# A change to a kernel

A Trainium2 kernel in raw Bass for eight cores. Each change is traced through the code before it is run; then its result is given, and at the end why.

## The inputs

From the reference program:

~~~python
kernel_name = 'mk_seq_postln_d1_jaxref_1024_683f3a'
def setup_inputs(seed: int = 0):
    np.random.seed(seed)
    _w = jnp.asarray
    def _L0_attn_setup():
        import jax, jax.numpy as jnp
        import numpy as np
        DIM = 1024
        NUM_HEADS = 16
        NUM_KV_HEADS = 2
        HEAD_DIM = DIM // NUM_HEADS
        REPEATS = NUM_HEADS // NUM_KV_HEADS
        WINDOW = 256
        HALF = WINDOW // 2
        BATCH, SEQ = (2, 2048)
        key = jax.random.key(seed)
        ks = jax.random.split(key, 9)
        sc = 1.0 / np.sqrt(DIM)
        return {'x': jax.random.normal(ks[0], (BATCH, SEQ, DIM), jnp.float32), 'Wq': jax.random.normal(ks[1], (DIM, NUM_HEADS * HEAD_DIM), jnp.float32) * sc, 'bq': jax.random.normal(ks[2], (NUM_HEADS * HEAD_DIM,), jnp.float32) * 0.01, 'Wk': jax.random.normal(ks[3], (DIM, NUM_KV_HEADS * HEAD_DIM), jnp.float32) * sc, 'bk': jax.random.normal(ks[4], (NUM_KV_HEADS * HEAD_DIM,), jnp.float32) * 0.01, 'Wv': jax.random.normal(ks[5], (DIM, NUM_KV_HEADS * HEAD_DIM), jnp.float32) * sc, 'bv': jax.random.normal(ks[6], (NUM_KV_HEADS * HEAD_DIM,), jnp.float32) * 0.01, 'Wo': jax.random.normal(ks[7], (DIM, DIM), jnp.float32) * sc, 'bo': jax.random.normal(ks[8], (DIM,), jnp.float32) * 0.01}
    _L0_attn_in = _L0_attn_setup()
    def _L0_ffn_setup():
        import jax, jax.numpy as jnp
        import numpy as np
        DIM = 1024
        def _reference_tuple_inner(x, W_r, W_k, W_v, mu_r, mu_k):
            B, T, C = x.shape
            x_prev = jnp.concatenate([jnp.zeros((B, 1, C), x.dtype), x[:, :-1, :]], axis=1)
            xr = mu_r * x + (1.0 - mu_r) * x_prev
            xk = mu_k * x + (1.0 - mu_k) * x_prev
            r = jax.nn.sigmoid(jnp.einsum('btc,dc->btd', xr, W_r))
            k = jnp.einsum('btc,dc->btd', xk, W_k)
            k_act = jnp.square(jax.nn.relu(k))
            out = r * jnp.einsum('btc,dc->btd', k_act, W_v)
            new_state = x[:, -1, :]
            return (out, new_state)
        key = jax.random.key(seed)
        ks = jax.random.split(key, 6)
        B, T, C = (8, 2048, DIM)
        x = jax.random.normal(ks[0], (B, T, C), dtype=jnp.float32)
        s = 1.0 / np.sqrt(C)
        W_r = jax.random.uniform(ks[1], (C, C), jnp.float32, -s, s)
        W_k = jax.random.uniform(ks[2], (C, C), jnp.float32, -s, s)
        W_v = jax.random.uniform(ks[3], (C, C), jnp.float32, -s, s)
        mu_r = jax.random.uniform(ks[4], (C,), jnp.float32)
        mu_k = jax.random.uniform(ks[5], (C,), jnp.float32)
        return {'x': x, 'W_r': W_r, 'W_k': W_k, 'W_v': W_v, 'mu_r': mu_r, 'mu_k': mu_k}
    _L0_ffn_in = _L0_ffn_setup()
    _d = {
        "L0_attn_x": _L0_attn_in["x"],
        "L0_attn_Wq": _L0_attn_in["Wq"],
        "L0_attn_bq": _L0_attn_in["bq"],
        "L0_attn_Wk": _L0_attn_in["Wk"],
        "L0_attn_bk": _L0_attn_in["bk"],
        "L0_attn_Wv": _L0_attn_in["Wv"],
        "L0_attn_bv": _L0_attn_in["bv"],
        "L0_attn_Wo": _L0_attn_in["Wo"],
        "L0_attn_bo": _L0_attn_in["bo"],
        "L0_ffn_W_r": _L0_ffn_in["W_r"],
        "L0_ffn_W_k": _L0_ffn_in["W_k"],
        "L0_ffn_W_v": _L0_ffn_in["W_v"],
        "L0_ffn_mu_r": _L0_ffn_in["mu_r"],
        "L0_ffn_mu_k": _L0_ffn_in["mu_k"],
    }
    _x0 = _d["L0_attn_x"]
    _d["L0_attn_x"] = jax.random.normal(jax.random.fold_in(jax.random.key(seed), 1), (4, 4096, 1024), dtype=_x0.dtype)
    del _x0
    return _d
~~~

## The kernel

This version passes the check below.

~~~python
import numpy as np
import concourse.bass as bass
import concourse.mybir as mybir
from concourse.bass_utils import run_bass_kernel_spmd
from contextlib import ExitStack
F32 = mybir.dt.float32
BF16 = mybir.dt.bfloat16
AF = mybir.ActivationFunctionType
ALU = mybir.AluOpType
D = 1024
KC = 8
B_ = 4
S = 4096
T = 2048
NT = 17
NB = 33
NKEY = 19
XC = 192 + T + 128
NP = 4 * NB
NH = 8
F0 = 62
FP = 13
NSLOT = F0 + FP * NH + 6
BIG = 1.0e30
XW = (512, 512, 512, 512, 320)
QLO = (128, 0, 0, 0, 0)
QHI = (512, 512, 512, 512, 192)
GSLOT = (None, 8, 24, 36, 48)
BT = 18
def plan_units():
    units, slot_units = [], {n: [] for n in range(-1, NSLOT)}
    def put(n, u):
        slot_units[n].append(len(units))
        units.append(u)
    put(-1, ("K", 0, 0))
    for dc in range(3):
        put(-1, ("q", 0, dc))
    todo = {0: [("q", 0, 3), ("q", 0, 4)], 1: [("q", 0, 5), ("q", 0, 6)], 2: [("q", 0, 7), ("V", 0, 0)]}
    todo.update({3: [("W", 0, 0)], 4: [("W", 0, 1)]})
    for g in range(1, 5):
        free = [n for n in range(GSLOT[g], NSLOT) if n not in (15, 16, 18, 19)]
        us = [("K", g, 0), ("V", g, 0), ("W", g, 0), ("W", g, 1)] + [("q", g, dc) for dc in range(8)]
        todo.update({n: [u] for n, u in zip(free, us)})
    ffn = [("k", j) for j in range(4)] + [(a, t, nh) for a in "rv" for t in range(2) for nh in range(2)]
    for n in range(NSLOT):
        for u in todo.get(n, ()):
            put(n, u)
        tau, i = divmod(n - 10, 8)
        if 1 <= tau < NT and i in (0, 1):
            put(n, ("o", tau, i))
        if n in (15, 16):
            put(n, ("o", 0, n - 15))
        b, i = divmod(n - 2, 4)
        if 0 <= b < BT and n > 2:
            if n == 3:
                put(n, ("T", 0, 0))
            put(n, ("Tt"[i % 2], b, i // 2))
        h, f = divmod(n - F0, FP)
        if 0 <= h < NH and f < 12:
            u = ffn[f]
            put(n, ("k", h, u[1]) if u[0] == "k" else (u[0], 2 * h + u[1], u[2]))
    return units, slot_units
UNITS, SLOT = plan_units()
INDEX = {u: k for k, u in enumerate(UNITS)}
def plan_rows():
    used, sq1, y, sq2, fin = set(), [], [], [], []
    def place(n):
        while n in used and n < NP:
            n += 1
        used.add(n)
        return n
    tau = r = 0
    while tau < NT or r < 2 * NH:
        first = 17 if tau == 0 else 8 * tau + 12
        second = F0 + FP * (r // 2) + 11 + 2 * (r % 2)
        if r == 2 * NH or (tau < NT and first <= second):
            sq1.append(place(first))
            y.append(place(sq1[-1] + 2))
            tau += 1
        else:
            sq2.append(place(second))
            fin.append(place(sq2[-1] + 2))
            r += 1
    return sq1, y, sq2, fin
SQ1, YOUT, SQ2, FIN = plan_rows()
BY_ACT = "KVqkrT"
ACT_COUNT, DVE_COUNT = [], []
for _u in UNITS:
    ACT_COUNT.append((ACT_COUNT[-1] if ACT_COUNT else 0) + (_u[0] in BY_ACT))
    DVE_COUNT.append((DVE_COUNT[-1] if DVE_COUNT else 0) + (_u[0] not in BY_ACT))
def build_nc():
    nc = bass.Bass("TRN2", target_bir_lowering=False)
    st = ExitStack()
    def dram(name, shape, kind="ExternalInput"):
        return nc.dram_tensor(name, shape, F32, kind=kind)
    def sb(name, shape, dt=BF16):
        return st.enter_context(nc.sbuf_tensor(name, shape, dt))
    def sem(name):
        return st.enter_context(nc.semaphore(name))
    xt_in = [dram("xt%d" % g, [4, 128, 2, XW[g]]) for g in range(5)]
    xres = dram("xres", [NT * 128, D])
    wq_in = dram("wq", [4, 128, KC, 256])
    wk_in = dram("wk", [128, KC, 128])
    wv_in = dram("wv", [128, KC, 128])
    wo_in = dram("wo", [KC, 128, D])
    wr_in = dram("wr", [KC, 128, D])
    wkf_in = dram("wkf", [KC, 128, D])
    wvf_in = dram("wvf", [KC, 128, D])
    cols_in = dram("cols", [128, 32])
    bo_in = dram("bo", [128, D])
    mask_in = dram("mask", [128, 2, 64])
    ident_in = dram("ident", [128, 256])
    out = dram("out", [T, D], "ExternalOutput")
    bufx = sb("bufx", [128, 2, KC, 512])
    bufq = sb("bufq", [128, KC, D])
    w16k = sb("w16k", [128, KC, 128])
    w16v = sb("w16v", [128, KC, 128])
    w16o = sb("w16o", [128, KC, D])
    w16r = sb("w16r", [128, KC, D])
    w16kf = sb("w16kf", [128, KC, D])
    w16vf = sb("w16vf", [128, KC, D])
    qy = sb("qy", [128, NT, 8, 128])
    k16 = sb("k16", [128, XC])
    vt = sb("vt", [128, 64 + XC + 64])
    v16 = sb("v16", [128, 2, NKEY, 128])
    p16 = sb("p16", [128, 2, 2, 2, 2, 320])
    pt = sb("pt", [128, 2, 2, 2, 5, 128])
    ao = sb("ao", [128, 2, 8, 128])
    zx = sb("zx", [128, 2, D], F32)
    yT = sb("yT", [128, 2, KC, 272])
    zb = sb("zb", [128, 2, D], F32)
    junk = sb("junk", [128, D])
    mask = sb("mask_s", [128, 2, 64])
    ident = sb("ident_s", [128, 256])
    cols = sb("cols_s", [128, 32], F32)
    bkm = sb("bkm", [128, 4], F32)
    nmax = sb("nmax", [128, 4, 2], F32)
    sall = sb("sall", [128, 2, 8], F32)
    rall = sb("rall", [128, 2, 8], F32)
    st1 = sb("st1", [128, 2, 12], F32)
    st2 = sb("st2", [128, 2, 12], F32)
    mhalf = sb("mhalf", [128, 1], F32)
    psc = st.enter_context(nc.psum_tensor("psc", [128, 4, 512], F32))
    po = st.enter_context(nc.psum_tensor("po", [128, 512], F32))
    pm = st.enter_context(nc.psum_tensor("pm", [128, 3, 512], F32))
    pm16 = pm[:, :, :].bitcast(BF16)
    xt = bufx
    krelu = vt[:, 0:1024].rearrange("p (a b) -> p a b", b=512)
    wq = [bufq[:, 2 * j:2 * j + 2, :].rearrange("p a (b c) -> p (a b) c", c=256) for j in range(4)]
    rows64, eye = ident[:, 0:128], ident[:, 128:256]
    qb = qy[:, :, :, :].rearrange("p t a b -> p (t a b)").rearrange("p (s a b) -> p s a b", a=8, b=64)
    xr = [bufx[:, 1 - h, 0:4, :].rearrange("p a (b c) -> p (a b) c", c=256) for h in range(2)]
    xk = [bufx[:, 1 - h, 4:8, :].rearrange("p a (b c) -> p (a b) c", c=256) for h in range(2)]
    kact = [bufq[:, 2 * h:2 * h + 2, :].rearrange("p a (b c) -> p (a b) c", c=256) for h in range(2)]
    th = [bufq[:, 4 + 2 * h:6 + 2 * h, :].bitcast(F32).rearrange("p a b -> p (a b)") for h in range(2)]
    bq_s, bk_s, bv_s = cols[:, 0:8], cols[:, 8:9], cols[:, 9:10]
    m_lo, m_hi = cols[:, 10:11], cols[:, 11:12]
    mur_s, muk_s = cols[:, 12:20], cols[:, 20:28]
    d_cols, d_mask, d_ident = sem("d_cols"), sem("d_mask"), sem("d_ident")
    d_bo = [sem("d_bo%d" % j) for j in range(2)]
    d_wk, d_wv, d_wo = sem("d_wk"), sem("d_wv"), sem("d_wo")
    d_wr, d_wkf, d_wvf = sem("d_wr"), sem("d_wkf"), sem("d_wvf")
    d_wq = [sem("d_wq%d" % j) for j in range(4)]
    d_xt = [sem("d_xt%d" % g) for g in range(5)]
    d_xres = [sem("d_xres%d" % j) for j in range(2)]
    d_out = [sem("d_out%d" % j) for j in range(2)]
    d_pt = [[sem("d_pt%d%d" % (r, j)) for j in range(2)] for r in range(2)]
    d_yT = [sem("d_yT%d" % j) for j in range(2)]
    s_qk, s_mm, s_av, s_lo = sem("s_qk"), sem("s_mm"), sem("s_av"), sem("s_lo")
    s_cst, s_mx, s_rc, s_nm = sem("s_cst"), sem("s_mx"), sem("s_rc"), sem("s_nm")
    s_ed, s_z2, s_pc, s_d, s_mix = sem("s_ed"), sem("s_z2"), sem("s_pc"), sem("s_d"), sem("s_mix")
    s_ka = sem("s_ka")
    s_ex, s_ea, s_ao, s_sq1 = sem("s_ex"), sem("s_ea"), sem("s_ao"), sem("s_sq1")
    s_y, s_sq2, s_o = sem("s_y"), sem("s_sq2"), sem("s_o")
    s_p, s_ln1, s_ln2 = sem("s_p"), sem("s_ln1"), sem("s_ln2")
    def key_group(b):
        return min((64 * b + 319) // 512, 4)
    def value_group(b):
        return min((b // 2 + 2 + b % 2) // 4, 4)
    def tensor(e):
        def qk(n):
            b, j = divmod(n, 4)
            if j == 0:
                e.wait_ge(s_ea, ACT_COUNT[INDEX[("K", key_group(b), 0)]])
            if b % 8 == 6 or b == 0:
                e.wait_ge(s_ea, ACT_COUNT[INDEX[("q", (b + 2) // 8, 2 * j + 1)]])
            if n >= 2:
                e.wait_ge(s_ex, n - 1)
            for g in range(2):
                e.matmul(psc[:, 2 * (n % 2) + g, 0:320],
                         qb[64 * g:64 * g + 64, b + 1, 2 * j:2 * j + 2, :],
                         k16[64 * g:64 * g + 64, 64 * b:64 * b + 320],
                         start=True, stop=False)
            for g in range(2):
                edges = psc[:, 2 * (n % 2) + g, 0:320].rearrange("p (c w) -> p c w", w=64)[:, 0:5:4, :]
                mm = e.matmul(edges, rows64[64 * g:64 * g + 64, :], mask[64 * g:64 * g + 64, :, :],
                              start=False, stop=True)
            mm.then_inc(s_qk, 1)
        def unit(u):
            kind, a, b = UNITS[u]
            bank = u % 3
            if u >= 3:
                if UNITS[u - 3][0] in BY_ACT:
                    e.wait_ge(s_ea, ACT_COUNT[u - 3])
                else:
                    e.wait_ge(s_ed, DVE_COUNT[u - 3])
            if kind in "Tt":
                g = "Tt".index(kind)
                if kind == "T":
                    e.wait_ge(s_nm, 2 * a + b + 1)
                src = p16[:, a % 2, b, g, :, :].rearrange("p s w -> p (s w)")
                for c in range(5):
                    mm = e.transpose(pm16[:, bank, 128 * c:128 * c + 128], src[:, 128 * c:128 * c + 128], eye)
            elif kind == "W":
                e.wait_ge(s_ea, ACT_COUNT[INDEX[("V", a, 0)]])
                if a == 0:
                    e.wait_ge(s_cst, 1)
                for c in range(-(-XW[a] // 128)):
                    lo = 512 * a + 64 - 64 * b + 128 * c
                    mm = e.transpose(pm16[:, bank, 128 * c:128 * c + 128], vt[:, lo:lo + 128], eye)
            elif kind in "KV":
                w, w_sem = (w16k, d_wk) if kind == "K" else (w16v, d_wv)
                if kind == "K":
                    e.wait_ge(d_xt[a], 64)
                if a == 0:
                    e.wait_ge(w_sem, 16)
                for kc in range(KC):
                    mm = e.matmul(pm[:, bank, 0:XW[a]], w[:, kc, :], xt[:, a % 2, kc, 0:XW[a]],
                                  start=(kc == 0), stop=(kc == KC - 1))
            elif kind == "q":
                if a == 0 and b % 2 == 0:
                    e.wait_ge(d_wq[b // 2], 16)
                for kc in range(KC):
                    mm = e.matmul(pm[:, bank, 0:QHI[a] - QLO[a]],
                                  wq[b // 2][:, kc, 128 * (b % 2):128 * (b % 2) + 128],
                                  xt[:, a % 2, kc, QLO[a]:QHI[a]],
                                  start=(kc == 0), stop=(kc == KC - 1))
            elif kind == "o":
                if b == 0:
                    e.wait_ge(s_ao, 2 * a + 1)
                if a == 0 and b == 0:
                    e.wait_ge(s_cst, 1)
                if a == 0 and b == 0:
                    e.wait_ge(d_wo, 128)
                for kc in range(KC):
                    mm = e.matmul(pm[:, bank, :], ao[:, a % 2, kc, :], w16o[:, kc, 512 * b:512 * b + 512],
                                  start=(kc == 0), stop=(kc == KC - 1))
            elif kind == "k":
                if b == 0:
                    e.wait_ge(s_mix, 8 * a + 8)
                if a == 0 and b == 0:
                    e.wait_ge(d_wkf, 128)
                for j in range(2):
                    dc = 2 * b + j
                    for kc in range(KC):
                        mm = e.matmul(pm[:, bank, 256 * j:256 * j + 256],
                                      w16kf[:, kc, 128 * dc:128 * dc + 128],
                                      xk[a % 2][:, kc, :],
                                      start=(kc == 0), stop=(kc == KC - 1))
            elif kind == "r":
                if a == 0 and b == 0:
                    e.wait_ge(d_wr, 128)
                for kc in range(KC):
                    mm = e.matmul(pm[:, bank, :],
                                  xr[(a // 2) % 2][:, kc, 128 * (a % 2):128 * (a % 2) + 128],
                                  w16r[:, kc, 512 * b:512 * b + 512],
                                  start=(kc == 0), stop=(kc == KC - 1))
            else:
                if a % 2 == 0 and b == 0:
                    e.wait_ge(s_ka, 4 * (a // 2) + 4)
                if a == 0 and b == 0:
                    e.wait_ge(d_wvf, 128)
                for kc in range(KC):
                    mm = e.matmul(pm[:, bank, :],
                                  kact[(a // 2) % 2][:, kc, 128 * (a % 2):128 * (a % 2) + 128],
                                  w16vf[:, kc, 512 * b:512 * b + 512],
                                  start=(kc == 0), stop=(kc == KC - 1))
            mm.then_inc(s_mm, 1)
        def av(b):
            r, k = b % 2, b // 2
            if b < BT:
                e.wait_ge(s_ea, ACT_COUNT[INDEX[("T", b, 1)]])
                e.wait_ge(s_ed, DVE_COUNT[INDEX[("t", b, 1)]])
            else:
                e.wait_ge(d_pt[r][0], 16 * ((b - BT) // 2 + 1))
                e.wait_ge(d_pt[r][1], 16 * ((b - BT) // 2 + 1))
            e.wait_ge(s_ed, DVE_COUNT[INDEX[("W", value_group(b), 1)]])
            if b >= 1:
                e.wait_ge(s_ao, b)
            even = [(0, 64, 2, k + r + 2), (0, 128, 0, k + r), (0, 128, 1, k + r + 1)]
            odd = [(0, 128, 3, k + 1), (0, 128, 4, k + 2), (64, 128, 2, k)]
            for kind, parts in enumerate((even, odd)):
                for m, (lo, hi, c, vc) in enumerate(parts):
                    if lo == 64:
                        e.wait_ge(s_lo, b + 1)
                    for g in range(2):
                        mm = e.matmul(po[64 * g:64 * g + 64, :].rearrange("p (s k q) -> p k s q", k=2, q=128)[:, kind, :, :],
                                      v16[lo:hi, (b + kind) % 2, vc, 64 * g:64 * g + 64],
                                      pt[lo:hi, r, :, g, c, :],
                                      start=(m == 0), stop=(m == 2),
                                      tile_position=(lo, 64 * g), skip_group_check=True)
                    if hi == 64:
                        mm.then_inc(s_lo, 1)
            mm.then_inc(s_av, 1)
        for u in SLOT[-1]:
            unit(u)
        e.wait_ge(d_mask, 16)
        e.wait_ge(d_ident, 16)
        qk(0)
        for n in range(NSLOT):
            if n < 3:
                for u in SLOT[n]:
                    unit(u)
            if n + 1 < NP:
                qk(n + 1)
            if n >= 3:
                for u in SLOT[n]:
                    unit(u)
            b, i = divmod(n - 7, 4)
            if 0 <= b < NB and i == 0:
                av(b)
    def scalar(e):
        e.add_instruction(mybir.InstLoadActFuncSet(
            name=nc.get_next_instruction_name(), act_func_set_id=0, ins=[], outs=[]))
        def exp_step(n):
            b, j = divmod(n, 4)
            e.wait_ge(s_mx, n + 1)
            if 2 <= b < BT + 2 and j % 2 == 0:
                e.wait_ge(s_mm, INDEX[("t", b - 2, j // 2)] + 1)
            if b >= BT + 2 and j % 2 == 0:
                e.wait_ge(d_pt[b % 2][j // 2], 16 * ((b - BT) // 2))
            for g in range(2):
                a = e.activation(p16[:, b % 2, j // 2, g, j % 2, :], psc[:, 2 * (n % 2) + g, 0:320], AF.Exp,
                                 bias=nmax[:, n % 4, g:g + 1],
                                 accum_out=sall[:, b % 2, 2 * j + g:2 * j + g + 1])
            a.then_inc(s_ex, 1)
        def evac(u):
            kind, a, b = UNITS[u]
            if kind not in BY_ACT:
                return
            src = pm[:, u % 3, :]
            e.wait_ge(s_mm, u + 1)
            if kind == "T":
                if a >= 2:
                    e.wait_ge(s_av, a - 1)
                e.activation(pt[:, a % 2, b, 0, :, :], pm16[:, u % 3, 0:640].rearrange("p (c q) -> p c q", q=128),
                             AF.Copy).then_inc(s_ea, 1)
            elif kind in "KV":
                if a == 0 and kind == "K":
                    e.wait_ge(s_cst, 1)
                if kind == "K":
                    dst = k16[:, 512 * a:512 * a + XW[a]]
                else:
                    dst = vt[:, 64 + 512 * a:64 + 512 * a + XW[a]]
                bias = bk_s if kind == "K" else bv_s
                edge = bkm[:, 0:2] if kind == "K" else bkm[:, 2:4]
                if a == 0:
                    e.activation(dst[:, 0:192], src[:, 0:192], AF.Identity, bias=edge[:, 0:1])
                    e.activation(dst[:, 192:512], src[:, 192:512], AF.Identity,
                                 bias=bias).then_inc(s_ea, 1)
                elif a == 4:
                    e.activation(dst[:, 0:192], src[:, 0:192], AF.Identity, bias=bias)
                    e.activation(dst[:, 192:320], src[:, 192:320], AF.Identity,
                                 bias=edge[:, 1:2]).then_inc(s_ea, 1)
                else:
                    e.activation(dst, src, AF.Identity, bias=bias).then_inc(s_ea, 1)
            elif kind == "q":
                w = QHI[a] - QLO[a]
                b0 = (512 * a + QLO[a] - 128) // 64
                e.activation(qb[:, b0 + 1:b0 + 1 + w // 64, b, :],
                             src[:, 0:w].rearrange("p (t c) -> p t c", c=64),
                             AF.Identity, bias=bq_s[:, b:b + 1]).then_inc(s_ea, 1)
            elif kind == "k":
                if a == 0 and b == 0:
                    e.wait_ge(s_mm, INDEX[("W", 1, 1)] + 1)
                if 4 * a + b >= 2:
                    e.wait_ge(s_ka, 4 * a + b - 1)
                e.activation(krelu[:, b % 2, :], src, AF.Relu).then_inc(s_ea, 1)
            else:
                if a >= 2 and b == 0:
                    e.wait_ge(s_ed, DVE_COUNT[INDEX[("v", a - 2, 1)]])
                e.activation(th[a % 2][:, 512 * b:512 * b + 512], src, AF.Tanh,
                             scale=0.5).then_inc(s_ea, 1)
        def ao_out(b):
            tau, half = divmod(b + 1, 2)
            e.wait_ge(s_av, b + 1)
            if tau >= 2 and half == 0:
                e.wait_ge(s_mm, INDEX[("o", tau - 2, 1)] + 1)
            e.activation(ao[:, tau % 2, :, 64 * half:64 * half + 64],
                         po[:, :].rearrange("p (a q) -> p a q", q=64), AF.Copy).then_inc(s_ao, 1)
        def square(u):
            kind, a, b = UNITS[u]
            if kind != "k":
                return
            e.wait_ge(s_ea, ACT_COUNT[u])
            if a >= 2 and b == 0:
                e.wait_ge(s_mm, INDEX[("v", 2 * (a - 2) + 1, 1)] + 1)
            e.activation(kact[a % 2][:, 2 * b:2 * b + 2, :],
                         krelu[:, b % 2, :].rearrange("p (a b) -> p a b", b=256),
                         AF.Square).then_inc(s_ka, 1)
        def squares_1(tau):
            before = sum(1 for m in SQ2 if m < SQ1[tau])
            e.wait_ge(s_ed, DVE_COUNT[INDEX[("o", tau, 1)]])
            if tau >= 1:
                e.wait_ge(s_sq1, tau)
            if before >= 1:
                e.wait_ge(s_sq2, before)
            if tau >= 2:
                e.wait_ge(s_ln1, tau - 1)
            e.activation(junk[:, :], zx[:, tau % 2, :], AF.Square,
                         accum_out=st1[:, tau % 2, 2:3]).then_inc(s_sq1, 1)
        def rows_y(tau):
            e.wait_ge(s_ln1, tau + 1)
            e.activation(qy[:, tau, :, :].rearrange("p a b -> p (a b)"), zx[:, tau % 2, :],
                         AF.Identity, scale=st1[:, tau % 2, 8:9],
                         bias=st1[:, tau % 2, 9:10]).then_inc(s_y, 1)
        def squares_2(r):
            before = sum(1 for m in SQ1 if m <= SQ2[r])
            e.wait_ge(s_z2, r + 1)
            e.wait_ge(s_sq1, before)
            if r >= 1:
                e.wait_ge(s_sq2, r)
            if r >= 2:
                e.wait_ge(s_ln2, r - 1)
            e.activation(junk[:, :], zb[:, r % 2, :], AF.Square,
                         accum_out=st2[:, r % 2, 2:3]).then_inc(s_sq2, 1)
        def rows_out(r):
            e.wait_ge(s_ln2, r + 1)
            e.activation(zb[:, r % 2, :], zb[:, r % 2, :], AF.Identity,
                         scale=st2[:, r % 2, 8:9], bias=st2[:, r % 2, 9:10]).then_inc(s_o, 1)
        for u in SLOT[-1]:
            evac(u)
        exp_step(0)
        for n in range(NSLOT):
            if n < 3:
                for u in SLOT[n]:
                    evac(u)
            if n + 1 < NP:
                exp_step(n + 1)
            for u in SLOT[n - 1]:
                square(u)
            b, i = divmod(n - 8, 4)
            if 0 <= b < NB and i == 0:
                ao_out(b)
            if n in SQ1:
                squares_1(SQ1.index(n))
            if n in YOUT:
                rows_y(YOUT.index(n))
            if n in SQ2:
                squares_2(SQ2.index(n))
            if n in FIN:
                rows_out(FIN.index(n))
            if n >= 3:
                for u in SLOT[n]:
                    evac(u)
    def vector(e):
        e.memset(vt[:, 0:64], 0.0)
        e.memset(vt[:, 64 + XC:128 + XC], 0.0)
        e.memset(ao[:, 0, :, 0:64], 0.0)
        e.memset(mhalf[:, :], -0.5)
        e.wait_ge(d_cols, 16)
        e.tensor_tensor(bkm[:, 0:1], bk_s, m_lo, ALU.mult)
        e.tensor_tensor(bkm[:, 1:2], bk_s, m_hi, ALU.mult)
        e.tensor_tensor(bkm[:, 2:3], bv_s, m_lo, ALU.mult)
        e.tensor_tensor(bkm[:, 3:4], bv_s, m_hi, ALU.mult).then_inc(s_cst, 1)
        def max_step(n):
            e.wait_ge(s_qk, n + 1)
            e.tensor_reduce(nmax[:, n % 4, :], psc[:, 2 * (n % 2):2 * (n % 2) + 2, 0:320],
                            mybir.AxisListType.X, ALU.max, negate=True).then_inc(s_mx, 1)
        def normalise(b, pair):
            e.wait_ge(s_ex, 4 * b + 2 * pair + 2)
            e.reciprocal(rall[:, b % 2, 4 * pair:4 * pair + 4],
                         sall[:, b % 2, 4 * pair:4 * pair + 4]).then_inc(s_rc, 1)
            e.wait_ge(s_rc, 2 * b + pair + 1)
            for j in range(2):
                for g in range(2):
                    part = p16[:, b % 2, pair, g, j, :]
                    r = 4 * pair + 2 * j + g
                    t = e.tensor_scalar(part, part, rall[:, b % 2, r:r + 1], None, ALU.mult)
            t.then_inc(s_nm, 1)
        def evac(u):
            kind, a, b = UNITS[u]
            if kind in BY_ACT:
                return
            src = pm[:, u % 3, :]
            e.wait_ge(s_mm, u + 1)
            if kind == "t":
                if a >= 2:
                    e.wait_ge(s_av, a - 1)
                e.tensor_copy(pt[:, a % 2, b, 1, :, :],
                              pm16[:, u % 3, 0:640].rearrange("p (c q) -> p c q", q=128)).then_inc(s_ed, 1)
            elif kind == "W":
                chunks = -(-XW[a] // 128)
                e.tensor_copy(v16[:, b, 4 * a:4 * a + chunks, :],
                              pm16[:, u % 3, 0:128 * chunks].rearrange("p (c q) -> p c q", q=128)).then_inc(s_ed, 1)
            elif kind == "o":
                z = zx[:, a % 2, 512 * b:512 * b + 512]
                if b == 0:
                    e.wait_ge(d_xres[a % 2], 16 * (a // 2 + 1))
                    if a >= 2:
                        e.wait_ge(s_ln1, a - 1)
                e.scalar_tensor_tensor(z, src, 1.0, z, ALU.mult, ALU.add,
                                       accum_out=st1[:, a % 2, b:b + 1]).then_inc(s_ed, 1)
            else:
                e.wait_ge(s_ea, ACT_COUNT[INDEX[("r", a, b)]])
                if a >= 2 and b == 0:
                    e.wait_ge(d_out[a % 2], 16 * (a // 2))
                e.scalar_tensor_tensor(zb[:, a % 2, 512 * b:512 * b + 512],
                                       th[a % 2][:, 512 * b:512 * b + 512], 1.0, src,
                                       ALU.add, ALU.mult).then_inc(s_ed, 1)
        def second_sum(r):
            e.wait_ge(s_ed, DVE_COUNT[INDEX[("v", r, 1)]])
            if r >= 2:
                e.wait_ge(s_ln2, r - 1)
            e.scalar_tensor_tensor(zb[:, r % 2, :], zb[:, r % 2, :], 0.5,
                                   qy[:, r + 1, :, :].rearrange("p a b -> p (a b)"),
                                   ALU.mult, ALU.add,
                                   accum_out=st2[:, r % 2, 0:1]).then_inc(s_z2, 1)
        def shift_diff(h):
            par = h % 2
            e.wait_ge(d_yT[par], 16 * (2 * (h // 2) + 2 + par))
            if h == 0:
                e.wait_ge(d_yT[1], 16)
            if h < 2:
                e.wait_ge(s_mm, INDEX[("q", 3 + h, 7)] + 1)
            e.tensor_copy(yT[:, par, :, 15:16], yT[:, 1 - par, :, 271:272]).then_inc(s_pc, 1)
            if h >= 2:
                e.wait_ge(s_mm, INDEX[("r", 2 * (h - 2) + 1, 1)] + 1)
            e.wait_ge(s_pc, h + 1)
            e.tensor_tensor(xr[par][:, :, :], yT[:, par, :, 16:272], yT[:, par, :, 15:271],
                            ALU.subtract).then_inc(s_d, 1)
        def mix(h, c):
            par = h % 2
            if c == 0:
                e.wait_ge(s_d, h + 1)
            e.scalar_tensor_tensor(xk[par][:, c, :], xr[par][:, c, :], muk_s[:, c:c + 1],
                                   yT[:, par, c, 15:271], ALU.mult, ALU.add)
            e.scalar_tensor_tensor(xr[par][:, c, :], xr[par][:, c, :], mur_s[:, c:c + 1],
                                   yT[:, par, c, 15:271], ALU.mult, ALU.add).then_inc(s_mix, 1)
        max_step(0)
        for n in range(NSLOT):
            if n + 1 < NP:
                max_step(n + 1)
            b, i = divmod(n - 1, 4)
            if 0 <= b < NB and i in (0, 2):
                normalise(b, i // 2)
            for u in SLOT[n - 1]:
                if UNITS[u][0] == "v" and UNITS[u][2] == 1:
                    second_sum(UNITS[u][1])
            h, c = divmod(n - F0 + 10, FP)
            if 0 <= h < NH and c < 8:
                if c == 0:
                    shift_diff(h)
                mix(h, c)
            for u in SLOT[n]:
                evac(u)
    def gpsimd(e):
        def x_piece(g, j):
            e.dma_start(xt[:, g % 2, 2 * j:2 * j + 2, 0:XW[g]], xt_in[g].ap()[j]).then_inc(d_xt[g], 16)
        def wq_piece(j):
            e.dma_start(wq[j], wq_in.ap()[j]).then_inc(d_wq[j], 16)
        def add_xres(tau):
            e.wait_ge(d_bo[tau % 2], 16 * (tau // 2 + 1))
            e.dma_start(zx[:, tau % 2, :], xres.ap()[128 * tau:128 * tau + 128, :],
                        accum_op=ALU.add).then_inc(d_xres[tau % 2], 16)
        def wo_piece(c):
            e.dma_start(w16o[:, c, :], wo_in.ap()[c]).then_inc(d_wo, 16)
        e.dma_start(w16k[:, :, :], wk_in.ap()).then_inc(d_wk, 16)
        for j in range(4):
            x_piece(0, j)
        e.wait_ge(d_wk, 16)
        wq_piece(0)
        e.dma_start(mask[:, :, :], mask_in.ap()).then_inc(d_mask, 16)
        e.dma_start(ident[:, :], ident_in.ap()).then_inc(d_ident, 16)
        wq_piece(1)
        e.wait_ge(d_xt[0], 64)
        wq_piece(2)
        e.wait_ge(d_wq[0], 16)
        wq_piece(3)
        e.wait_ge(d_wq[1], 16)
        e.dma_start(w16v[:, :, :], wv_in.ap()).then_inc(d_wv, 16)
        for j in range(4):
            x_piece(1, j)
        e.wait_ge(d_wq[2], 16)
        for c in range(2):
            wo_piece(c)
        e.wait_ge(d_wq[3], 16)
        for c in range(2, 5):
            wo_piece(c)
        e.wait_ge(d_xt[1], 64)
        for c in range(5, 8):
            wo_piece(c)
        for j in range(2):
            add_xres(j)
        def small(ins, s=s_p):
            nonlocal n_p
            n_p += 1
            ins.then_inc(s, 1)
            e.wait_ge(s_p, n_p)
        n_p = 0
        def layer_norm(stat, two, masked, done):
            total = stat[:, 0:1]
            if two:
                small(e.tensor_tensor(stat[:, 3:4], stat[:, 0:1], stat[:, 1:2], ALU.add))
                total = stat[:, 3:4]
            small(e.tensor_scalar(stat[:, 4:5], total, -1.0 / D, 0.0, ALU.mult, ALU.add))
            small(e.tensor_tensor(stat[:, 5:6], stat[:, 4:5], stat[:, 4:5], ALU.mult))
            small(e.tensor_scalar(stat[:, 6:7], stat[:, 2:3], 1.0 / D, 1e-5, ALU.mult, ALU.add))
            small(e.tensor_tensor(stat[:, 7:8], stat[:, 6:7], stat[:, 5:6], ALU.subtract))
            if masked:
                small(e.tensor_tensor(stat[:, 10:11], stat[:, 7:8], mhalf[:, :], ALU.pow))
                small(e.tensor_tensor(stat[:, 8:9], stat[:, 10:11], m_lo, ALU.mult))
            else:
                small(e.tensor_tensor(stat[:, 8:9], stat[:, 7:8], mhalf[:, :], ALU.pow))
            e.tensor_tensor(stat[:, 9:10], stat[:, 4:5], stat[:, 8:9], ALU.mult).then_inc(done, 1)
        e.wait_ge(s_cst, 1)
        for n in range(NSLOT):
            if n - 1 in SQ1:
                tau = SQ1.index(n - 1)
                e.wait_ge(s_sq1, tau + 1)
                layer_norm(st1[:, tau % 2, :], True, tau == 0, s_ln1)
            if n - 2 in YOUT[:NT - 2]:
                add_xres(YOUT.index(n - 2) + 2)
            piece = 3 * ((n - 12) // 4) + (n - 12) % 4 if n >= 12 and (n - 12) % 4 < 3 else -1
            if 0 <= piece < 36:
                e.wait_ge(s_ex, n)
            if 0 <= piece < 4:
                if piece == 0:
                    e.wait_ge(s_mm, INDEX[("q", 0, 7)] + 1)
                x_piece(2, piece)
            if 4 <= piece < 9:
                e.dma_start(w16kf[:, piece - 4, :], wkf_in.ap()[piece - 4]).then_inc(d_wkf, 16)
            if 9 <= piece < 13:
                if piece == 9:
                    e.wait_ge(s_mm, INDEX[("q", 1, 7)] + 1)
                x_piece(3, piece - 9)
            if 13 <= piece < 16:
                e.dma_start(w16kf[:, piece - 8, :], wkf_in.ap()[piece - 8]).then_inc(d_wkf, 16)
            if 16 <= piece < 19:
                e.dma_start(w16r[:, piece - 16, :], wr_in.ap()[piece - 16]).then_inc(d_wr, 16)
            if 19 <= piece < 23:
                if piece == 19:
                    e.wait_ge(s_mm, INDEX[("q", 2, 7)] + 1)
                x_piece(4, piece - 19)
            if 23 <= piece < 28:
                e.dma_start(w16r[:, piece - 20, :], wr_in.ap()[piece - 20]).then_inc(d_wr, 16)
            if 28 <= piece < 36:
                e.dma_start(w16vf[:, piece - 28, :], wvf_in.ap()[piece - 28]).then_inc(d_wvf, 16)
            if n - 1 in SQ2:
                r = SQ2.index(n - 1)
                e.wait_ge(s_sq2, r + 1)
                layer_norm(st2[:, r % 2, :], False, False, s_ln2)
    def sync(e):
        e.dma_start(cols[:, :], cols_in.ap()).then_inc(d_cols, 16)
        for j in range(2):
            e.dma_start(zx[:, j, :], bo_in.ap()).then_inc(d_bo[j], 16)
        def p_transpose(b, pair):
            r = b % 2
            e.wait_ge(s_nm, 2 * b + pair + 1)
            e.wait_ge(s_av, b - 1)
            if b >= BT + 2:
                e.wait_ge(d_pt[r][pair], 16 * ((b - BT) // 2))
            e.dma_start(pt[:, r, pair, :, :, :].rearrange("p g c q -> p (g c) q"),
                        p16[:, r, pair, :, :, :].rearrange("p g s w -> p (g s w)"),
                        transpose=True).then_inc(d_pt[r][pair], 16)
        def y_transpose(tau, par, col, before):
            e.wait_ge(s_y, tau + 1)
            if before >= 1:
                e.wait_ge(d_yT[par], 16 * before)
            e.dma_start(yT[:, par, :, 16 + col:144 + col], qy[:, tau, :, :],
                        transpose=True).then_inc(d_yT[par], 16)
        for n in range(NSLOT):
            b, j = divmod(n - 1, 4)
            if BT <= b < NB and j in (0, 2):
                p_transpose(b, j // 2)
            h, f = divmod(n - F0 + 14, FP)
            if 0 <= h < NH and f in (0, 2):
                par = h % 2
                if h == 0 and f == 0:
                    y_transpose(0, 1, 128, 0)
                if f == 0 and h >= 1:
                    e.wait_ge(s_pc, h)
                y_transpose(2 * h + 1 + f // 2, par, 64 * f, 2 * (h // 2) + par + f // 2)
            if n - 1 in YOUT[:NT - 2]:
                tau = YOUT.index(n - 1)
                e.wait_ge(s_y, tau + 1)
                e.dma_start(zx[:, tau % 2, :], bo_in.ap()).then_inc(d_bo[tau % 2], 16)
            if n - 1 in FIN:
                r = FIN.index(n - 1)
                e.wait_ge(s_o, r + 1)
                if r >= 2:
                    e.wait_ge(d_out[r % 2], 16 * (r // 2))
                e.dma_start(out.ap()[128 * r:128 * r + 128, :], zb[:, r % 2, :]) \
                    .then_inc(d_out[r % 2], 16)
        e.wait_ge(d_out[0], 16 * NH)
        e.wait_ge(d_out[1], 16 * NH)
    with nc.Block() as block:
        @block.sync
        def _(e):
            sync(e)
        @block.gpsimd
        def _(e):
            gpsimd(e)
        @block.tensor
        def _(e):
            tensor(e)
        @block.scalar
        def _(e):
            scalar(e)
        @block.vector
        def _(e):
            vector(e)
    st.close()
    nc.finalize()
    return nc
_NC_CACHE = None
def _get_nc():
    global _NC_CACHE
    if _NC_CACHE is None:
        _NC_CACHE = build_nc()
    return _NC_CACHE
def _by_chunks(w):
    return np.ascontiguousarray(w.reshape(KC, 128, w.shape[1]))
def _rows_first(w):
    n = w.shape[1]
    return np.ascontiguousarray(w.reshape(KC, 128, n).transpose(1, 0, 2))
def _host_inputs(L0_attn_x, L0_attn_Wq, L0_attn_bq, L0_attn_Wk, L0_attn_bk,
                 L0_attn_Wv, L0_attn_bv, L0_attn_Wo, L0_attn_bo,
                 L0_ffn_W_r, L0_ffn_W_k, L0_ffn_W_v, L0_ffn_mu_r, L0_ffn_mu_k):
    x = np.ascontiguousarray(np.asarray(L0_attn_x, dtype=np.float32))
    heads = np.array([h for i in range(8) for h in (i, 8 + i)])
    order = (heads[:, None] * 64 + np.arange(64)[None, :]).reshape(-1)
    wq = _rows_first(np.asarray(L0_attn_Wq, np.float32)[:, order])
    r = np.arange(128)[:, None] % 64
    w = np.arange(64)[None, :]
    mask = np.stack([np.where(w >= r, 0.0, -BIG), np.where(w < r, 0.0, -BIG)], 1).astype(np.float32)
    shared = dict(
        wq=np.ascontiguousarray(wq.reshape(128, KC, 4, 256).transpose(2, 0, 1, 3)),
        wk=_rows_first(np.asarray(L0_attn_Wk, np.float32)),
        wv=_rows_first(np.asarray(L0_attn_Wv, np.float32)),
        wo=_by_chunks(np.asarray(L0_attn_Wo, np.float32)[order, :]),
        wr=_by_chunks(np.asarray(L0_ffn_W_r, np.float32).T),
        wkf=_by_chunks(np.asarray(L0_ffn_W_k, np.float32).T),
        wvf=_by_chunks(np.asarray(L0_ffn_W_v, np.float32).T),
        bo=np.ascontiguousarray(np.tile(np.asarray(L0_attn_bo, np.float32).reshape(1, D), (128, 1))),
        mask=mask,
        ident=np.concatenate([np.tile(np.eye(64, dtype=np.float32), (2, 2)),
                              np.eye(128, dtype=np.float32)], 1),
    )
    bq = np.asarray(L0_attn_bq, np.float32)[order].reshape(8, 128).T
    in_maps = []
    for core in range(8):
        b, h = divmod(core, 2)
        t0 = h * T
        lo = t0 - 192
        xp = np.zeros((XC, D), dtype=np.float32)
        s_lo, s_hi = max(lo, 0), min(lo + XC, S)
        xp[s_lo - lo:s_hi - lo, :] = x[b, s_lo:s_hi, :]
        xT = np.ascontiguousarray(xp.T).reshape(KC, 128, XC).transpose(1, 0, 2)
        cols = np.zeros((128, 32), dtype=np.float32)
        cols[:, 0:8] = bq
        cols[:, 8] = np.asarray(L0_attn_bk, np.float32)
        cols[:, 9] = np.asarray(L0_attn_bv, np.float32)
        cols[:, 10] = 0.0 if h == 0 else 1.0
        cols[:, 11] = 1.0 if h == 0 else 0.0
        cols[:, 12:20] = np.asarray(L0_ffn_mu_r, np.float32).reshape(8, 128).T
        cols[:, 20:28] = np.asarray(L0_ffn_mu_k, np.float32).reshape(8, 128).T
        m = dict(shared)
        for g in range(5):
            xg = xT[:, :, 512 * g:512 * g + XW[g]].reshape(128, 4, 2, XW[g])
            m["xt%d" % g] = np.ascontiguousarray(xg.transpose(1, 0, 2, 3))
        m["xres"] = np.ascontiguousarray(xp[64:64 + NT * 128, :])
        m["cols"] = cols
        in_maps.append(m)
    return in_maps
def kernel(**inputs):
    in_maps = _host_inputs(**inputs)
    nc = _get_nc()
    res = run_bass_kernel_spmd(nc, in_maps, core_ids=list(range(8)))
    full = np.empty((B_, S, D), dtype=np.float32)
    for core in range(8):
        b, h = divmod(core, 2)
        full[b, h * T:(h + 1) * T, :] = np.asarray(res.results[core]["out"])
    return full
~~~

## The check

Each version is built for the chip and then run in the instruction-level simulator with its race detector on. The run must end, and the outputs must be finite and agree with the reference within bounds. A version can fail by a data race, a semaphore race, a deadlock, NaN or inf, wrong values, a read of memory that it has not written, or a refusal by the build. The simulator fills memory that was never written with NaN and refuses most reads of bytes that still belong to an earlier tile.

## Change 1, to the kernel above

~~~diff
--- before.py
+++ after.py
@@ -83,6 +83,14 @@
             r += 1
     return sq1, y, sq2, fin
 SQ1, YOUT, SQ2, FIN = plan_rows()
+def plan_y():
+    slots = {}
+    for tau in range(NT):
+        h = max(tau - 1, 0) // 2
+        free = F0 + FP * (h - 1) - 9 if h >= 1 else 0
+        slots.setdefault(max(YOUT[tau] + 1, free), []).append(tau)
+    return slots
+YT = plan_y()
 BY_ACT = "KVqkrT"
 ACT_COUNT, DVE_COUNT = [], []
 for _u in UNITS:
@@ -619,8 +627,8 @@
                 tau = SQ1.index(n - 1)
                 e.wait_ge(s_sq1, tau + 1)
                 layer_norm(st1[:, tau % 2, :], True, tau == 0, s_ln1)
-            if n - 2 in YOUT[:NT - 2]:
-                add_xres(YOUT.index(n - 2) + 2)
+            if n - 6 in YOUT[:NT - 2]:
+                add_xres(YOUT.index(n - 6) + 2)
             piece = 3 * ((n - 12) // 4) + (n - 12) % 4 if n >= 12 and (n - 12) % 4 < 3 else -1
             if 0 <= piece < 36:
                 e.wait_ge(s_ex, n)
@@ -652,6 +660,7 @@
                 layer_norm(st2[:, r % 2, :], False, False, s_ln2)
     def sync(e):
         e.dma_start(cols[:, :], cols_in.ap()).then_inc(d_cols, 16)
+        e.wait_ge(d_xt[1], 64)
         for j in range(2):
             e.dma_start(zx[:, j, :], bo_in.ap()).then_inc(d_bo[j], 16)
         def p_transpose(b, pair):
@@ -673,18 +682,15 @@
             b, j = divmod(n - 1, 4)
             if BT <= b < NB and j in (0, 2):
                 p_transpose(b, j // 2)
-            h, f = divmod(n - F0 + 14, FP)
-            if 0 <= h < NH and f in (0, 2):
+            for tau in YT.get(n, ()):
+                if tau == 0:
+                    y_transpose(0, 1, 128, 0)
+                    continue
+                h, half = divmod(tau - 1, 2)
                 par = h % 2
-                if h == 0 and f == 0:
-                    y_transpose(0, 1, 128, 0)
-                if f == 0 and h >= 1:
+                if half == 0 and h >= 1:
                     e.wait_ge(s_pc, h)
-                y_transpose(2 * h + 1 + f // 2, par, 64 * f, 2 * (h // 2) + par + f // 2)
-            if n - 1 in YOUT[:NT - 2]:
-                tau = YOUT.index(n - 1)
-                e.wait_ge(s_y, tau + 1)
-                e.dma_start(zx[:, tau % 2, :], bo_in.ap()).then_inc(d_bo[tau % 2], 16)
+                y_transpose(tau, par, 128 * half, 2 * (h // 2) + par + half)
             if n - 1 in FIN:
                 r = FIN.index(n - 1)
                 e.wait_ge(s_o, r + 1)
~~~

### Trace

1. The diff, hunk by hunk.
   - Module level: new `plan_y()` and `YT`, a map from sync slot to a list of `tau`, built from `YOUT`, `F0`, `FP`.
   - gpsimd loop: `add_xres(tau + 2)` moves from `n - 2 in YOUT[:NT - 2]` to `n - 6`. Touches `zx`, `d_bo`, `d_xres`.
   - sync start: `e.wait_ge(d_xt[1], 64)` added between the `cols` load and the two `bo` loads into `zx`.
   - sync loop: the `(h, f)` schedule of `y_transpose` is replaced by a walk over `YT.get(n, ())`. Touches `qy`, `yT`, `d_yT`, `s_pc`.
   - Same hunk: the four lines under `if n - 1 in YOUT[:NT - 2]:` go, namely the slot test, the `s_y` wait, and the `bo` DMA into `zx` with its `then_inc(d_bo[tau % 2], 16)`.

2. `plan_y` by hand. `plan_rows` starts with `place(17)`, so `SQ1[0] = 17` and `YOUT[0] = 19`. For `tau = 0`, `h = 0` and `free = 0`, so the slot is 20. `tau = 1`: `SQ1 = place(20)`, `YOUT = 22`, slot 23. `tau = 2`: `place(28)`, `YOUT = 30`, slot 31. `tau = 3`: `h = 1`, `free = 62 + 0 - 9 = 53`; `place(36)`, `YOUT = 38`, slot 53. `tau = 4` also has `h = 1`: `YOUT = 46`, slot 53, listed after 3. `tau = 16`: `h = 7`, `free = 62 + 78 - 9 = 131`, while `first` is 140, so its slot is a little past 142, below `NSLOT = 172`. Every `tau` gets a slot the loop reaches.

3. Does the early wait on sync block its own supplier? `d_xt[1]` is raised by `x_piece(1, j)` on gpsimd, four times 16, giving 64. Before those, gpsimd waits on `d_wk`, `d_xt[0]`, `d_wq[0]` and `d_wq[1]`, all raised by its own DMAs. The first gpsimd wait on sync's `bo` loads is in `add_xres(0)`, after `x_piece(1, ...)`. The `cols` load, which vector needs for `s_cst`, is issued before the new wait. No cycle here.

4. Are the `y_transpose` counts the same under the new walk? `tau = 0`: parity 1, column 128, before 0. `tau = 1`: `h = 0`, half 0, parity 0, before 0. `tau = 2`: half 1, column 128, before 1, so `d_yT[0]` reaches 32. `tau = 3`: `h = 1`, parity 1, before `0 + 1 + 0 = 1`. `tau = 4`: before 2, so `d_yT[1]` reaches 48. `tau = 5`: `h = 2`, parity 0, before 2. `shift_diff(0)` wants `d_yT[0] >= 32` and `d_yT[1] >= 16`; `shift_diff(1)` wants `16 * 3 = 48`. These match.

5. Does an earlier transpose overwrite live `yT` bytes? `tau = 3` and `4` rewrite parity 1, whose column 271 is read by the copy in `shift_diff(0)`. `if half == 0 and h >= 1: e.wait_ge(s_pc, h)` holds `tau = 3` until that copy has signalled, and `tau = 4` follows on the same sequencer. For `h = 2`, `s_pc >= 2` comes from `shift_diff(1)`, issued on vector after all eight `mix(0, c)`; the Trainium skill says that the queue is strict FIFO and that the next Vector operation does not start until the pipe empties. The source `qy[:, tau]` is guarded by `s_y >= tau + 1` inside `y_transpose`. All these transposes and `p_transpose` are issued by sync, so they form one stream in the skill's account of transposes in flight.

6. Can sync stall at slot 53 on `s_pc >= 1`? `shift_diff(0)` sits at vector slot `62 - 10 = 52` and needs the transposes of `tau` 0, 1, 2 from sync slots 20, 23, 31. The schedule alone creates no cycle, provided `s_y` reaches 3.

7. Who raises `d_bo` now? Increments remaining: only the opening loop, `e.dma_start(zx[:, j, :], bo_in.ap()).then_inc(d_bo[j], 16)` for `j = 0, 1`. Final values: `d_bo[0] = 16`, `d_bo[1] = 16`. The removed block supplied the other fifteen increments, `tau = 0..14`. No other line in the kernel names `d_bo` in a `then_inc`, and the hunk's line count (18 old, 15 new) leaves no unseen addition.

8. What waits on `d_bo`? `add_xres(tau)` begins `e.wait_ge(d_bo[tau % 2], 16 * (tau // 2 + 1))`. First trips: `add_xres(0)` and `add_xres(1)` each want 16, satisfied. Next trip: gpsimd slot `n = YOUT[0] + 6 = 25` calls `add_xres(2)`, wanting `d_bo[0] >= 32`. The value stays 16 for ever. A later trip such as `tau = 8` would want 80, and `tau = 16` would want 144.

9. Is slot 25 reached and is the call unconditional? At `n = 18` gpsimd runs `layer_norm` for `tau = 0`, and at `n = 21` (`SQ1[1] = 20`) for `tau = 1`; their inputs need only `d_xres` of 16 each, present. `piece` work at `n` from 12 to 24 waits on `s_ex` and `s_mm`, which advance in that range. The test `n - 6 in YOUT[:15]` at 25 gives 19, which is in the list. So gpsimd stops there on every schedule.

10. What follows from the stop? Vector's `evac` of `("o", 2, 0)` waits `d_xres[0] >= 32`, never raised. Vector stops, so `s_ed` and `s_mx` stop; tensor then stops on bank reuse and scalar on `s_mx`. Sync passes `tau = 0` and `1`, then waits at slot 31 on `s_y >= 3`, which needs `s_ln1 = 3` from gpsimd. Nothing can free `d_bo[0]`.

11. Does another fault come before? The early `yT` writes before the stop are `tau = 0` and `1`, into disjoint parities, and `yT` is not shared with another buffer. `zx` rows for `tau = 2` are never touched. No new operand form appears and no buffer grows, so the build has nothing new to refuse.

12. Weighing: the new transpose schedule and the early `d_xt[1]` wait hold on the printed lines. The removed `bo` reload takes away the only increments that could lift `d_bo` above 16, while `add_xres(2)` still asks for 32. The forecast is a hang at gpsimd slot 25, certain on every schedule and ahead of any output.

Verdict before the run: it deadlocks (chance of passing: 3 in 100).

### Result

The version deadlocked.

~~~text
DeadlockException: Deadlock detected!
simulate(): machine quiescent with 5 timeline(s) still parked — deadlock:
  Core 0: PL is stuck at I-360 (EventSemaphore, just before kernel.py:572): d_bo0 (Sem103) is 16 and must be >= 32. Everything found on this core that adds to it has run; SP I-48 (DMACopy, kernel.py:665) is the last in program order.
  Core 0: SP is stuck at I-54 (EventSemaphore, just before kernel.py:679): s_y (Sem148) is 2 and must be >= 3. ACT I-4798 (Activation, kernel.py:422) would add 1, but comes 29 instructions after I-4769, where ACT is stuck; 14 more instructions would add to it.
  Core 0: ACT is stuck at I-4769 (EventSemaphore, just before kernel.py:341): s_mx (Sem135) is 28 and must be >= 29. DVE I-5996 (TensorReduce, kernel.py:476) would add 1, but comes 4 instructions after I-5992, where DVE is stuck; 103 more instructions would add to it.
  Core 0: DVE is stuck at I-5992 (EventSemaphore, just before kernel.py:510): d_xres0 (Sem120) is 16 and must be >= 32. PL I-361 (DMACopy, kernel.py:572) would add 16, but comes 1 instruction after I-360, where PL is stuck; 7 more instructions would add to it.
  Core 0: PE is stuck at I-1547 (EventSemaphore, just before kernel.py:254): s_ed (Sem138) is 21 and must be >= 22. DVE I-5994 (TensorScalarPtr, kernel.py:510) would add 1, but comes 2 instructions after I-5992, where DVE is stuck; 90 more instructions would add to it.
~~~

## Trying a fix

Steps 7 to 10 found this fault. PL at I-360 is `add_xres(2)`, wanting `d_bo[0] >= 32`; SP I-48, the opening `bo` load, left 16. The deleted reload must return. Beside `if n - 1 in FIN:` it keeps the new transpose schedule and the later `add_xres`.

~~~diff
--- before.py
+++ after.py
@@ -692,4 +692,8 @@
                     e.wait_ge(s_pc, h)
                 y_transpose(tau, par, 128 * half, 2 * (h // 2) + par + half)
+            if n - 1 in YOUT[:NT - 2]:
+                tau = YOUT.index(n - 1)
+                e.wait_ge(s_y, tau + 1)
+                e.dma_start(zx[:, tau % 2, :], bo_in.ap()).then_inc(d_bo[tau % 2], 16)
             if n - 1 in FIN:
                 r = FIN.index(n - 1)
~~~

Fifteen reloads again follow their `s_y` waits and supply every count that `add_xres` asks for. The first comes at sync slot 20, its add at gpsimd slot 25, its consumer at vector slot 26. The risk is sync stalling on `s_pc` ahead of a reload: at slots 53, 66, 79, 92, 105, 118 and 131 the supplier sits one vector slot earlier, and the reloads it needs come before. No memory is added. Chance of passing: 91 in 100.

The patched version passed the check.

The run confirms the cause, but was not made on a chip. The patch cures the fault and takes back only the deletion of the reload. A slip: at "118 and 131" no transpose is due, since `YOUT[13]` is 118 and `YOUT[15]` is 134; those `s_pc` waits come at sync slots 119 and 135, with more slack.

## Why change 1 failed

A wait above every increment that can arrive never passes; that rule is in the code's own counts. The Trainium skill's page on debugging hangs lists unsatisfiable semaphore waits as a cause of hangs, so a chip would hang too (not run). Before the change, each later `add_xres` had its own `bo` reload. The DMA put the bias back into `zx` before the accumulate, and its `s_y` wait kept that write behind `rows_y`.

The trace in hindsight. The trace's forecast was right, by the right cause. Steps 7 and 8 decided it, and step 10 named the later stops.

Step 5 is too strong in "the next Vector operation does not start until the pipe empties": the Trainium skill's VectorE page adds that a next op that is not held starts earlier. For the transpose of `tau = 5` the printed waits give the order without that claim: the unit `("k", 0, 0)` waits `s_mix >= 8`, `qk(64)` follows it on tensor, and vector waits for `qk(64)` in `max_step(64)`, before `shift_diff(1)`. The failing run never got there, and the patched version keeps the line.

The patched version also keeps the moved `add_xres`, the `d_xt[1]` wait and `plan_y`, and its pass settles those doubts for the simulator.

To carry over. When a change deletes a `then_inc`, recount for its semaphore the increments that remain and that can come before each wait still standing.
